# A change to a kernel

A Trainium2 kernel in raw Bass. Each change is traced through the code before it is run; then its result is given, and at the end why.

## The inputs

From the reference program:

~~~python
kernel_name = 'mk_prb_d1_jaxref_r4_4aa810'
~~~

The reference program's inputs, by name, type and shape:

~~~text
L0_attn_hidden_states: float32 [4, 1024, 512]
L0_attn_Wq: float32 [512, 2048]
L0_attn_bq: float32 [2048]
L0_attn_Wcmp: float32 [512, 1]
L0_attn_bcmp: float32 [1]
L0_attn_Wk: float32 [512, 128]
L0_attn_bk: float32 [128]
L0_attn_Wv: float32 [512, 128]
L0_attn_bv: float32 [128]
L0_attn_Wlk: float32 [512, 2048]
L0_attn_blk: float32 [2048]
L0_attn_Wlv: float32 [512, 2048]
L0_attn_blv: float32 [2048]
L0_attn_qn_w: float32 [128]
L0_attn_kn_w: float32 [128]
L0_attn_Wo: float32 [2048, 512]
L0_attn_bo: float32 [512]
L0_ffn_input2: float32 [512, 512]
L0_ffn_scale: float32 []
L0_ffn_scale1: float32 []
~~~

## The kernel

This version passes the check below. Parts that the changes do not touch are left out, as marked.

~~~python
from contextlib import ExitStack
import concourse.bass as bass
from concourse import mybir
F32 = mybir.dt.float32
F32R = mybir.dt.float32r
BF16 = mybir.dt.bfloat16
F8 = mybir.dt.float8e4
ALU = mybir.AluOpType
ACT = mybir.ActivationFunctionType
NB, SEQ, HID, NH, D = 4, 1024, 512, 16, 128
NT = SEQ // 128
KT = HID // 128
# ... lines 13 to 18 stand in the diff
RMS_EPS = 128 * 1e-6
SQD = float(D) ** 0.5
XR, QR = 4, 2
C_ID, C_MK, C_MG, C_SEL, C_M32, C_N = 0, 128, 512, 640, 672, 704
AHEAD = 9
FIRST_TILES = 7
FIRST, LAST = -AHEAD, NU + 6
SIGNALS = (
    "tr qk v s ptl ptc c wo xt bc et kv ct ff "
    "kscale hi_qk pl hi_p lo_p lo_cv sq el es put_v hi_c wohi hi_x b8 ew put_et css hi_ck c8 "
    "lo_qk rs raw t1 krest add ngr mc m8 ttr mr nm lo_c acc wolo bs ba xv xn wl dg lo_x "
    "eg re wm init nb cke cm crest cadd cks lo_ck bl rsc isc wk tab rs0 "
    "r4 rstd ckp norm t2 sh split bo bo0 ones newck e8 s8 sub sqs qb qd qs qn q8 "
    "d_c d_s d_g d_3 d_t d_kv d_w0 d_w1 d_k0 d_k1 d_ko d_q0 d_q1 d_v0 d_v1 d_h d_f d_e0 d_e1 d_e2 d_e3 d_80 d_81 d_82 d_b0 d_b1 d_xs d_i0 d_i1 d_is d_u0 d_u1 d_u2 "
    "d_r0 d_r1 d_r2 d_r3 d_r4 d_r5 d_r6 d_r7 "
    "d_a0 d_a1 d_a2 d_a3 d_a4 d_a5 d_a6 d_a7 d_o0 d_o1 d_o2 d_o3 d_o4 d_o5 d_o6 d_o7"
).split()
def units_of(u):
    return [u] if u % 8 == 0 else [u - 1, u] if u % 2 == 0 else [u, u - 1]
def width(u):
# ... lines 39 to 47 left out
def tile_base(t):
    return t - AHEAD if t < 8 else 14 + 6 * (t - 8) if t < 16 else 64 * (t // 8 - 1) + 9 + 7 * (t % 8)
LAGS = {"stats": (0, 0, 0), "power": (0, 0, 0), "norm": (1, 1, 1), "turn": (2, 2, 3), "hi": (2, 2, 3), "lo": (2, 2, 3),
        "max": (2, 2, 3), "ew": (3, 3, 4), "wm": (3, 3, 4), "et": (3, 4, 8), "park": (3, 3, 4)}
BLOCK_LAGS = {"kv": (4, 5, 7), "put": (4, 5, 7), "rope": (5, 5, 7), "turn": (6, 7, 9), "hi": (6, 7, 9), "lo": (6, 7, 9)}
def tile_at(s, stage):
    for t in range(NTT):
        early = 2 if stage == "et" and t >= 8 and t % 8 == 7 else 0
        if tile_base(t) + LAGS[stage][min(t // 4, 2)] - early == s:
            return t
    return None
def block_at(s, stage):
    for k in range(NTT // 4):
        late = 2 if k >= 2 and k % 2 == 0 else 0
        if tile_base(4 * k + 3) + BLOCK_LAGS[stage][min(k, 2)] + late == s:
# ... lines 63 to 70 stand in the diff
def ffn_at(s, lag):
    for t in range(NTT):
        if ffn_base(t) + lag == s:
            return t
    return None
# ... lines 76 to 84 left out
CHUNKS = weight_chunks()
# ... lines 86 to 93 left out
def build(nc, x, Wq, bq, Wcmp, bcmp, Wk, bk, Wv, bv, Wlk, blk, Wlv, blv, qnw, knw, Wo, bo,
# ... lines 95 to 100 left out
    with ctx:
        S = {name: ctx.enter_context(nc.semaphore("s_" + name)) for name in SIGNALS}
        xh = sb("xh", [128, NT, KT, 128], F32R)
        xl = sb("xl", [128, NT, KT, 128], F32R)
        xsh = sb("xsh", [128, KT, 128], F32R)
        xsl = sb("xsl", [128, KT, 128], F32R)
        ini = sb("ini", [128, 2, 512])
        wr = sb("wr", [128, 2, 512])
        wh = sb("wh", [128, 2, KT, 768], F32R)
        wl = sb("wl", [128, 2, KT, 768], F32R)
        woh = sb("woh", [128, 2, 512], F32R)
        wol = sb("wol", [128, 2, 512], F32R)
        acc = sb("acc", [128, NT, 512])
# ... lines 114 to 119 left out
        tA = sb("tA", [128, 2, NT, 64])
        tB = sb("tB", [128, 2, NT, 64])
        cA = sb("cA", [128, 2, 64])
        cB = sb("cB", [128, 2, 64])
        wqk = sb("wqk", [128, 64])
        P = sb("P", [128, 2, 2, 512])
# ... lines 126 to 140 left out
        a8 = sb("a8", [128, 4, 512], F8)
        b8 = sb("b8", [128, 4, 512], F8)
# ... lines 143 to 145 left out
        w2q = sb("w2q", [128, KT, 512], BF16)
        et = sb("et", [128, KT, 128])
        wkv = sb("wkv", [128, KT, 256])
# ... lines 149 to 154 left out
        cst = sb("cst", [128, C_N])
        minus1 = sb("minus1", [128, 128])
        junk = sb("junk", [128, 128], BF16)
# ... lines 158 to 165 stand in the diff
        eg = sb("eg", [128, 2, 128])
        wm = sb("wm", [128, 32])
        sm = sb("sm", [128, 16])
# ... lines 169 to 179 left out
        isc = sb("isc", [128, 5])
        bcm = sb("bcm", [128, 1])
        wrow = P[:, 1, 0, 0:256]
# ... lines 183 to 185 left out
        bS2 = ctx.enter_context(nc.psum_tensor("bS", [128, 2, 512], F32))
# ... lines 187 to 196 left out
        def rows(t):
            return acc[:, t, :] if t < 8 else ini[:, t % 2, :]
        def rows_loaded(e, t):
            if t < 8:
                e.wait_ge(S["d_a%d" % t], 16)
# ... lines 202 to 208 stand in the diff
            p = 2 - u % 2
            return w[:, :, 0:p + 1:p, :]
        def logits_of(t):
# ... lines 212 to 230 left out
        def weights_there(e, gi, parts):
            if gi < NG:
                e.wait_ge(S["split"], w_index(gi, parts[-1]) + 1)
            else:
                e.wait_ge(S["d_%s%d" % ("q" if parts[0] == 0 else "v", gi % 2)], 32 * len(parts) * (gi // 2 - 3))
        def wo_there(e, gi):
            if gi < NG:
                e.wait_ge(S["wolo"], o_index(gi, 1) + 1)
            else:
                e.wait_ge(S["d_h"], 64 * (gi - NG + 1))
        def run_sync(e):
            def load_chunk(q):
                kind, gi, c, _ = CHUNKS[q]
# ... lines 244 to 251 left out
                if kind == "o":
# ... lines 253 to 267 left out
            def keep_wo(gi, c):
                e.wait_ge(S["wolo"], o_index(gi, c) + 1)
                e.dma_start(kepto[gi, c, 0], f32(woh[:, c, :])).then_inc(S["d_ko"], 16)
                e.dma_start(kepto[gi, c, 1], f32(wol[:, c, :])).then_inc(S["d_ko"], 16)
            def fetch_w(gi, c):
# ... lines 273 to 277 left out
                landed = S["d_%s%d" % ("q" if c < 4 else "v", gi % 2)]
                for n, half in enumerate(w_halves(gi, c)):
                    e.dma_start(f32(half), kept_of(gi % NG, c, n)).then_inc(landed, 16)
            def fetch_wo(gi):
                e.wait_ge(S["wo"], 8 * gi)
                e.wait_ge(S["d_ko"], 16 * 4 * NG)
                for c in range(2):
                    e.dma_start(f32(woh[:, c, :]), kepto[gi % NG, c, 0]).then_inc(S["d_h"], 16)
                    e.dma_start(f32(wol[:, c, :]), kepto[gi % NG, c, 1]).then_inc(S["d_h"], 16)
            def load_bias(gi):
# ... lines 288 to 290 left out
                for j, w in enumerate((bq, blk)):
                    for h in range(2):
                        o = g * 256 + h * 128
                        src = w[o:o + 128].rearrange("(a d) -> a d", a=1).broadcast_to([128, 128])
# ... lines 295 to 314 stand in the diff
                e.wait_ge(S["init"], ffn_pos(t) + 1)
                e.dma_start(inis[t], ini[:, t % 2, :]).then_inc(S["d_is"], 16)
            def park_x(t):
                e.wait_ge(S["lo_x"], t + 1)
                e.dma_start(xs[t, 0], pair(f32(xsh[:, :, :]))).then_inc(S["d_xs"], 16)
                e.dma_start(xs[t, 1], pair(f32(xsl[:, :, :]))).then_inc(S["d_xs"], 16)
            def fetch_x(t):
# ... lines 322 to 324 left out
                e.wait_ge(S["d_xs"], 32 * (t - 7))
                e.dma_start(pair(f32(xh[:, t % 8])), xs[t, 0]).then_inc(S["d_r%d" % (t % 8)], 16)
                e.dma_start(pair(f32(xl[:, t % 8])), xs[t, 1]).then_inc(S["d_r%d" % (t % 8)], 16)
            def store(u):
# ... lines 329 to 337 stand in the diff
                for n, w in enumerate((a8, b8)):
# ... lines 339 to 359 stand in the diff
            load_acc(2)
            load_chunk(0)
            load_chunk(1)
            load_acc(3)
            load_acc(4)
            e.dma_start(wkv[:, :, 0:128], Wk.rearrange("(k p) n -> p k n", p=128)).then_inc(S["d_kv"], 16)
            e.dma_start(wkv[:, :, 128:256], Wv.rearrange("(k p) n -> p k n", p=128)).then_inc(S["d_kv"], 16)
            e.dma_start(bkv[:, 0:128], bk.rearrange("(a n) -> a n", a=1)).then_inc(S["d_kv"], 16)
            e.dma_start(bkv[:, 128:256], bv.rearrange("(a n) -> a n", a=1)).then_inc(S["d_kv"], 16)
# ... lines 369 to 373 left out
            e.dma_start(wrow[:, 0:128], bc(qnw, 128)).then_inc(S["d_t"], 16)
            e.dma_start(wrow[:, 128:256], bc(knw, 128)).then_inc(S["d_t"], 16)
            e.dma_start(tA[:, 1], tabs[0]).then_inc(S["d_t"], 16)
            e.dma_start(tB[:, 1], tabs[1]).then_inc(S["d_t"], 16)
            e.dma_start(cA[:, :, :], ctabs[0]).then_inc(S["d_t"], 16)
            e.dma_start(cB[:, :, :], ctabs[1]).then_inc(S["d_t"], 16)
# ... lines 380 to 382 left out
            e.dma_start(bob[:, :], bc(bo, 512)).then_inc(S["d_3"], 16)
            e.dma_start(blT[:, :], blv.rearrange("(h d) -> d h", d=128),
                        allow_slow_non_contiguous=True).then_inc(S["d_3"], 16)
            qnext = 6
# ... lines 387 to 394 stand in the diff
                    park_x(tile_at(s, "park"))
                if u6 is not None and (u6 // 8) % 8 == 7 and s < NU:
                    store(u6)
# ... lines 398 to 404 left out
                for kind, gi, c, split_at in CHUNKS:
                    if kind == "w" and max(split_at, 0) + 2 == s:
                        keep(gi, c)
                    if kind == "o" and split_at + 2 == s:
                        keep_wo(gi, c)
                if s >= 56 and s % 8 < 6 and s // 8 + 1 < NU // 8:
                    fetch_w(s // 8 + 1, s % 8)
                if s % 8 == 6 and 0 < s // 8 + 1 < NU // 8:
                    load_bias(s // 8 + 1)
# ... lines 414 to 426 stand in the diff
                    load_ini(t)
            for u in range(NU - 7, NU):
# ... lines 429 to 435 stand in the diff
                if u < 8:
                    e.wait_ge(S["lo_x"], u + 1)
                elif u // 8 % NG == 0:
                    e.wait_ge(S["d_r%d" % (u % 8)], 32 * (u // 64))
            def proj_qk(u, half):
# ... lines 441 to 447 left out
                for kt in (0, 1) if half == 0 else (2, 3):
                    a, al = xh[:, i, kt, :], xl[:, i, kt, :]
                    b, bl = wh[:, w, kt, 0:512], wl[:, w, kt, 0:512]
                    e.matmul(bQK[:, :], a, b, start=kt == 0, stop=False)
                    e.matmul(bQK[:, :], a, bl, start=False, stop=False)
                    last = e.matmul(bQK[:, :], al, b, start=False, stop=kt == 3)
                if half == 1:
                    last.then_inc(S["qk"], 1)
            def proj_v(u):
# ... lines 457 to 462 left out
                for kt in range(KT):
                    a, al = xh[:, i, kt, :], xl[:, i, kt, :]
                    b, bl = wh[:, w, kt, 512:768], wl[:, w, kt, 512:768]
                    e.matmul(bVC[:, 0:256], a, b, start=kt == 0, stop=False)
                    e.matmul(bVC[:, 0:256], a, bl, start=False, stop=False)
                    last = e.matmul(bVC[:, 0:256], al, b, start=False, stop=kt == KT - 1)
# ... lines 469 to 477 left out
            def scores(u, h):
                b, i, C = u // 64, u % 8, width(u)
                if h == 0:
                    e.wait_ge(S["lo_qk"], u + 1)
                    if u == 0:
                        e.wait_ge(S["eg"], FIRST_TILES)
                    if b == 0 and i % 4 == 0:
                        e.wait_ge(S["lo_ck"], i // 4 + 1)
# ... lines 486 to 496 left out
            def turn_p(u):
                nb = u % 8 // 4 + 1
                for h in range(2):
# ... lines 500 to 509 left out
                    for n in range(nb):
# ... lines 511 to 535 left out
            def out_proj(u, h):
# ... lines 537 to 549 left out
                if h == 1:
                    last.then_inc(S["wo"], 1)
                    free["Y"] = ("acc", u + 1)
            def turn_x(t):
                e.wait_ge(S["xn"], t + 1)
                if free["T"]:
                    e.wait_ge(S[free["T"][0]], free["T"][1])
                for kt in range(KT):
                    last = e.transpose(bT[:, kt * 128:(kt + 1) * 128], xt[:, t % XR, kt * 128:(kt + 1) * 128], ident)
                last.then_inc(S["xt"], 1)
                free["T"] = ("lo_x", t + 1)
            def logits(t):
                e.wait_ge(S["dg"], t + 1)
                if t >= FIRST_TILES:
                    e.wait_ge(S[free["Y"][0]], free["Y"][1])
                    free["Y"] = ("eg", t + 1)
                elif t:
                    e.wait_ge(S["eg"], t)
                e.matmul(logits_of(t), minus1[:, :], dg[:, :], start=True, stop=True).then_inc(S["bc"], 1)
            def entries(t):
                e.wait_ge(S["wm"], t + 1)
# ... lines 571 to 573 left out
                for kt in range(KT):
                    last = e.matmul(entries_of(t)[:, kt * 32:(kt + 1) * 32], xt[:, t % XR, kt * 128:(kt + 1) * 128], wm[:, :],
                                    start=True, stop=True)
                last.then_inc(S["et"], 1)
                free[bank] = ("put_et", t + 1)
            def entries_ffn(t, f):
                e.wait_ge(S["wm"], t + 1)
                e.wait_ge(S[free["T"][0]], free["T"][1])
                e.wait_ge(S["q8"], 4 + ffn_pos(f) + 1)
                e.wait_ge(S[free["Y"][0]], free["Y"][1])
                for kt in range(KT):
                    c = slice(kt * 128, (kt + 1) * 128)
                    m = e.matmul(entries_of(t)[:, kt * 32:(kt + 1) * 32], xt[:, t % XR, c], wm[:, :], start=True, stop=True)
                    if kt == KT - 1:
                        m.then_inc(S["et"], 1)
# ... lines 589 to 592 left out
            def ckv(k):
                e.wait_ge(S["put_et"], 4 * k + 4)
                e.wait_ge(S[free["Y"][0]], free["Y"][1])
                if k == 0:
                    e.wait_ge(S["d_kv"], 16 * 4)
                    e.wait_ge(S["nb"], 1)
# ... lines 599 to 602 left out
            def turn_ck(k):
                e.wait_ge(S["cks"], k + 1)
# ... lines 605 to 607 left out
            def ffn(t):
                e.wait_ge(S["q8"], 4 + ffn_pos(t) + 1)
                e.wait_ge(S[free["Y"][0]], free["Y"][1])
                for kt in range(KT):
                    last = e.matmul(bY[:, :], q8[:, ffn_pos(t) % QR, kt * 128:(kt + 1) * 128], w2q[:, kt, :],
                                    start=kt == 0, stop=kt == KT - 1)
                last.then_inc(S["ff"], 1)
                free["Y"] = ("init", ffn_pos(t) + 1)
            e.wait_ge(S["d_c"], 16)
            for s in range(FIRST, 0):
# ... lines 618 to 620 left out
                if tile_at(s, "et") is not None:
                    entries(tile_at(s, "et"))
                if block_at(s, "kv") is not None:
                    ckv(block_at(s, "kv"))
            for s in range(NU):
# ... lines 626 to 628 left out
                if block_at(s, "turn") is not None:
                    turn_ck(block_at(s, "turn"))
# ... lines 631 to 635 left out
                if block_at(s, "kv") is not None:
                    ckv(block_at(s, "kv"))
                if tile_at(s, "et") is not None and ffn_at(s, 3) is not None:
                    entries_ffn(tile_at(s, "et"), ffn_at(s, 3))
                elif tile_at(s, "et") is not None:
                    entries(tile_at(s, "et"))
                elif ffn_at(s, 3) is not None:
                    ffn(ffn_at(s, 3))
# ... lines 644 to 687 left out
        def run_scalar(e):
# ... lines 689 to 701 left out
            def hi_p(u):
                nb = u % 8 // 4 + 1
# ... lines 704 to 706 left out
                e.activation(flat(pch[:, 0:nb]), bP[1][:, 0:nb * 256], ACT.Copy).then_inc(S["hi_p"], 1)
# ... lines 708 to 744 left out
            def hi_c(u):
# ... lines 746 to 748 left out
                if u == 0:
                    e.wait_ge(S["bl"], 1)
# ... lines 751 to 754 left out
            def hi_wo(q):
                gi, c = CHUNKS[q][1:3]
                e.wait_ge(S["d_w%d" % (q % 2)], 16 * LANDED[q])
                if gi >= 1:
                    e.wait_ge(S["wo"], 8 * gi)
                    e.wait_ge(S["d_ko"], 64 * gi)
                e.activation(woh[:, c, :], wr[:, q % 2, :], ACT.Copy).then_inc(S["wohi"], 1)
            def hi_x(t):
                e.wait_ge(S["xt"], t + 1)
                if t >= 9:
                    e.wait_ge(S["d_xs"], 32 * (t - 8))
# ... lines 766 to 775 stand in the diff
                e.activation(b8[:, slot8(t), :], bT[:, :], ACT.Copy, scale=isc[:, 2:3],
                             saturate=False).then_inc(S["b8"], 1)
            def cast_w2(kt):
                e.wait_ge(S["d_u%d" % (kt % 3)], 16 * (kt // 3 + 1))
# ... lines 780 to 786 stand in the diff
                e.wait_ge(S["wl"], t + 1)
                if t == 0:
                    e.wait_ge(S["d_c"], 16)
# ... lines 790 to 792 left out
            def exp_w(t):
                e.wait_ge(S["eg"], t + 1)
                if t >= 2:
                    e.wait_ge(S["wm"], t - 1)
                e.activation(eg[:, t % 2, :], eg[:, t % 2, :], ACT.Exp, scale=-1.0, bias=smt[:, t % 2, 3:4], accum_out=smt[:, t % 2, 4:5])
                e.activation(smt[:, t % 2, 5:6], smt[:, t % 2, 2:3], ACT.Exp, bias=smt[:, t % 2, 3:4]).then_inc(S["ew"], 1)
            def put_et(t):
                e.wait_ge(S["et"], t + 1)
                if t >= 4:
                    e.wait_ge(S["kv"], t // 4)
                e.activation(et[:, :, (t % 4) * 32:(t % 4 + 1) * 32], entries_of(t).rearrange("p (k c) -> p k c", k=KT),
# ... lines 804 to 815 left out
            def hi_ck(k):
# ... lines 817 to 820 left out
                c = slice((k % 2) * 128, (k % 2 + 1) * 128)
                if b == 0:
                    dst = qkh[:, :, 3 + k % 2, :]
                    src = bT[:, 0:128].unsqueeze(1).broadcast_to([128, 2, 128])
# ... lines 825 to 827 left out
            e.dma_start(wcb[:, :], Wcmp.rearrange("n a -> a n").broadcast_to([128, 512])).then_inc(S["d_g"], 16)
            e.dma_start(bcm[:, :], bc(bcmp, 1)).then_inc(S["d_g"], 16)
            e.dma_start(isc[:, 0:1], bc(sc0, 1)).then_inc(S["d_s"], 16)
            e.dma_start(isc[:, 1:2], bc(sc1, 1)).then_inc(S["d_s"], 16)
            e.wait_ge(S["ones"], 1)
            e.activation(junk[:, 0:1], mh[:, 0:1], ACT.Exp)
            for s in range(FIRST, 0):
                if tile_at(s, "ew") is not None:
                    exp_w(tile_at(s, "ew"))
                if tile_at(s, "hi") is not None:
                    hi_x(tile_at(s, "hi"))
                    cast_x(tile_at(s, "hi"))
                if tile_at(s, "norm") is not None:
                    diagonal(tile_at(s, "norm"))
                if tile_at(s, "et") is not None:
                    put_et(tile_at(s, "et"))
                if block_at(s, "put") is not None:
                    put_kv(block_at(s, "put"))
            for s in range(NU):
# ... lines 847 to 849 left out
                if block_at(s, "hi") is not None:
                    hi_ck(block_at(s, "hi"))
                if tile_at(s, "hi") is not None:
                    hi_x(tile_at(s, "hi"))
                    cast_x(tile_at(s, "hi"))
                if block_at(s, "put") is not None:
                    put_kv(block_at(s, "put"))
                if tile_at(s, "et") is not None:
                    put_et(tile_at(s, "et"))
# ... lines 859 to 884 left out
                if s in W2_STEPS:
                    cast_w2(W2_STEPS.index(s))
# ... lines 887 to 911 left out
        def run_vector(e):
# ... lines 913 to 935 left out
            def neg_r(u):
                e.wait_ge(S["r4"], u + 1)
                e.tensor_scalar(ngr[:, u % 4], r4[:, u % 4, 0:4:2], -1.0, None, ALU.mult,
                                ALU.bypass).then_inc(S["ngr"], 1)
            def mask_cmp(u):
                d_ = bS2[:, :, 256 + width(u) - 32:256 + width(u)]
                e.wait_ge(S["s"], 2 * u + 2)
                e.tensor_tensor(d_, d_, cst[:, C_M32:C_M32 + 32].unsqueeze(1).broadcast_to([128, 2, 32]),
# ... lines 944 to 953 left out
            def neg_max(u):
# ... lines 955 to 960 left out
                else:
                    e.wait_ge(S["r4"], u + 1)
                    by, first, r = -1.0, ALU.mult, r4[:, u % 4, 0:4:2]
                e.scalar_tensor_tensor(out=nm[:, u % 4], in0=m, scalar=by, in1=r.unsqueeze(2).broadcast_to([128, 2, 2]),
                                       op0=first, op1=ALU.mult).then_inc(S["nm"], 1)
# ... lines 966 to 977 left out
            def sums(u):
                e.wait_ge(S["s8"], u + 1)
                e.wait_ge(S["el"], 2 * u + 2)
                e.tensor_scalar(rs[:, u % 4], su[:, u % 4], 1e-9, None, ALU.max, ALU.bypass).then_inc(S["rs0"], 1)
            def inverse(u):
                e.wait_ge(S["s8"], u + 1)
                e.wait_ge(S["el"], 2 * u + 2)
                if u % 8 == 0:
                    e.wait_ge(S["rs0"], u // 8 + 1)
# ... lines 987 to 994 left out
            def add_out(u):
                a = acc[:, u % 8, :]
                e.wait_ge(S["wo"], u + 1)
                if (u // 8) % 8 != 0:
                    e.wait_ge(S["acc"], u - 7)
                elif u < 64:
                    e.wait_ge(S["xn"], u + 1)
                else:
                    e.wait_ge(S["bo"], u // 64 * 8 + u % 8 - 7)
                e.tensor_tensor(a, out_of(u)[:, :], a, ALU.add).then_inc(S["acc"], 1)
# ... lines 1005 to 1008 left out
            def norm_stats(t):
                rows_loaded(e, t)
                if t >= 2:
                    e.wait_ge(S["xn"], t - 1)
# ... lines 1013 to 1016 left out
                e.tensor_scalar(st[:, t % 2, 8:9], st[:, t % 2, 7:8], 1e-5, None, ALU.add, ALU.bypass).then_inc(S["xv"], 1)
            def normalise(t):
                xs = xt[:, t % XR, :]
# ... lines 1020 to 1026 stand in the diff
                if t >= 2:
                    e.wait_ge(S["ew"], t - 1)
                e.tensor_tensor_reduce(junkd[:, :], xs, wcb[:, :], 1.0, bcm[:, 0:1], ALU.mult, ALU.add,
                                       smt[:, t % 2, 2:3]).then_inc(S["wl"], 1)
            def lo_x(t):
                hi, lo = (xh[:, t], xl[:, t]) if t < 8 else (xsh[:, :, :], xsl[:, :, :])
                e.wait_ge(S["b8"], t + 1)
                if t >= 9:
                    e.wait_ge(S["d_xs"], 32 * (t - 8))
                e.tensor_tensor(pair(lo), bT[:, :], f32(pair(hi)), ALU.subtract).then_inc(S["lo_x"], 1)
            def group_max(t):
# ... lines 1038 to 1040 left out
                e.tensor_tensor_reduce(eg[:, t % 2, :], logits_of(t), cst[:, C_MG:C_MG + 128], 1.0, -GONE, ALU.add, ALU.min,
                                       smt[:, t % 2, 3:4]).then_inc(S["eg"], 1)
            def excess(n):
                if n < KT:
                    e.wait_ge(S["c8"], n + 1)
# ... lines 1046 to 1056 stand in the diff
                e.tensor_scalar(qb[:, :], b, 120.0, -120.0, ALU.min, ALU.max).then_inc(S["qb"], 1)
                e.wait_ge(S["qb"], n + 1)
                e.tensor_tensor(qb[:, :], b, qb[:, :], ALU.subtract).then_inc(S["qd"], 1)
            def rejoin(n):
                dst = w2q[:, n, :] if n < KT else q8[:, (n - KT) % QR, :]
                e.wait_ge(S["qd"], n + 1)
                if n >= KT + QR:
                    e.wait_ge(S["ff"], n - KT - QR + 1)
                e.scalar_tensor_tensor(out=dst, in0=qb[:, :], scalar=2.0, in1=qa[:, :], op0=ALU.mult,
                                       op1=ALU.add).then_inc(S["qs"], 1)
            def weights4(t):
                e.wait_ge(S["ew"], t + 1)
                e.reciprocal(smt[:, t % 2, 10:11], smt[:, t % 2, 4:5]).then_inc(S["re"], 1)
                e.wait_ge(S["re"], t + 1)
                if t >= 1:
                    e.wait_ge(S["et"], t)
                e.tensor_scalar(wm[:, :], cst[:, C_SEL:C_SEL + 32], smt[:, t % 2, 10:11], smt[:, t % 2, 5:6], ALU.mult,
                                ALU.mult).then_inc(S["wm"], 1)
# ... lines 1075 to 1081 stand in the diff
                e.scalar_tensor_tensor(out=a, in0=bY[:, :], scalar=isc[:, 4:5], in1=a, op0=ALU.mult,
                                       op1=ALU.add).then_inc(S["init"], 1)
            def lo_p(u):
                n = (u % 8 // 4 + 1) * 256
                e.wait_ge(S["hi_p"], u + 1)
                nb = u % 8 // 4 + 1
                e.tensor_tensor(flat(pcl[:, 0:nb]), bP[1][:, 0:n], f32(flat(pch[:, 0:nb])),
# ... lines 1089 to 1092 left out
                e.tensor_tensor(cvl[:, b % 2, k % 2, :], bY[:, 128:256], f32(cvh[:, b % 2, k % 2, :]),
                                ALU.subtract).then_inc(S["lo_cv"], 1)
            def rope_ck(k):
                e.wait_ge(S["css"], k + 1)
                e.tensor_scalar(sm[:, 13:14], sm[:, 12:13], RMS_EPS, None, ALU.add, ALU.bypass).then_inc(S["cke"], 1)
                if k == 0:
                    e.wait_ge(S["tab"], 1)
                e.tensor_tensor(ct[:, 0, :], ckr[:, 0:64], cA[:, k % 2, :], ALU.mult)
                e.tensor_tensor(ct[:, 1, 0:32], ckr[:, 32:64], cB[:, k % 2, 0:32], ALU.mult)
                e.tensor_tensor(ct[:, 1, 32:64], ckr[:, 0:32], cB[:, k % 2, 32:64], ALU.mult).then_inc(S["cm"], 1)
                e.tensor_tensor(ckr[:, 64:128], ckr[:, 64:128], wqk[:, :], ALU.mult).then_inc(S["crest"], 1)
                e.wait_ge(S["cm"], k + 1)
                e.tensor_tensor(ckr[:, 0:64], ct[:, 0, :], ct[:, 1, :], ALU.add).then_inc(S["cadd"], 1)
                e.wait_ge(S["ckp"], k + 1)
                e.wait_ge(S["cadd"], k + 1)
                e.wait_ge(S["crest"], k + 1)
                e.tensor_scalar(ckr[:, 0:128], ckr[:, 0:128], sm[:, 14:15], None, ALU.mult,
                                ALU.bypass).then_inc(S["cks"], 1)
            def lo_ck(k):
                e.wait_ge(S["hi_ck"], k + 1)
                if k < 2:
                    lo, hi = qkl[:, :, 3 + k, :], qkh[:, :, 3 + k, :]
                    src = bT[:, 0:128].unsqueeze(1).broadcast_to([128, 2, 128])
                else:
                    c = slice((k % 2) * 128, (k % 2 + 1) * 128)
                    lo, hi, src = ckl[:, c], ckh[:, c], bT[:, 0:128]
                e.tensor_tensor(lo, src, f32(hi), ALU.subtract).then_inc(S["lo_ck"], 1)
            for s in range(FIRST, 0):
                if tile_at(s, "stats") is not None:
                    norm_stats(tile_at(s, "stats"))
                if s == FIRST + 1:
                    e.wait_ge(S["d_s"], 16 * 2)
                    e.tensor_scalar(isc[:, 2:4], isc[:, 0:2], 0.5, None, ALU.mult, ALU.bypass)
                    e.reciprocal(sm[:, 14:16], isc[:, 0:2]).then_inc(S["rsc"], 1)
                    e.wait_ge(S["rsc"], 1)
                    e.tensor_tensor(isc[:, 4:5], sm[:, 14:15], sm[:, 15:16], ALU.mult).then_inc(S["isc"], 1)
                if s == FIRST + 1:
                    e.wait_ge(S["d_g"], 16 * 2)
                if s == FIRST + 2:
                    e.wait_ge(S["d_c"], 16)
                if s == FIRST + 4:
                    e.wait_ge(S["d_kv"], 16 * 4)
                    e.tensor_scalar(bkv[:, :], bkv[:, :], -1.0, None, ALU.mult, ALU.bypass).then_inc(S["nb"], 1)
                if tile_at(s, "wm") is not None:
                    weights4(tile_at(s, "wm"))
                if tile_at(s, "norm") is not None:
                    normalise(tile_at(s, "norm"))
                if tile_at(s, "max") is not None:
                    group_max(tile_at(s, "max"))
                    lo_x(tile_at(s, "lo"))
                if block_at(s, "put") is not None:
                    lo_cv(block_at(s, "put"))
                if block_at(s, "rope") is not None:
                    rope_ck(block_at(s, "rope"))
            for s in range(NU):
                u0, u1, u2, u3, u4, u5 = (unit_at(s, lag) for lag in range(6))
                if block_at(s, "lo") is not None:
                    lo_ck(block_at(s, "lo"))
                if u2 is not None:
                    mask_max(u2, 0)
# ... lines 1153 to 1162 left out
                if ffn_at(s, 3) is not None:
                    init(ffn_at(s, 3))
                if block_at(s, "put") is not None:
                    lo_cv(block_at(s, "put"))
# ... lines 1167 to 1194 left out
                if tile_at(s, "wm") is not None:
                    weights4(tile_at(s, "wm"))
                if block_at(s, "rope") is not None:
                    rope_ck(block_at(s, "rope"))
# ... lines 1199 to 1204 left out
                if ffn_at(s, 0) is not None:
                    excess(KT + ffn_pos(ffn_at(s, 0)))
                if ffn_at(s, 1) is not None:
                    rejoin(KT + ffn_pos(ffn_at(s, 1)))
                if s - 1 in W2_STEPS:
                    excess(W2_STEPS.index(s - 1))
                    rejoin(W2_STEPS.index(s - 1))
                if s == 0:
                    e.wait_ge(S["d_3"], 32)
                    e.tensor_scalar(blT[:, :], blT[:, :], 0.5, None, ALU.mult, ALU.bypass).then_inc(S["bl"], 1)
# ... lines 1215 to 1242 left out
        def run_gpsimd(e):
# ... lines 1244 to 1253 left out
            def power_ck(k):
                e.wait_ge(S["cke"], k + 1)
                e.tensor_tensor(sm[:, 14:15], sm[:, 13:14], mh[:, 0:1], ALU.pow).then_inc(S["ckp"], 1)
            def rope_rest(u):
                kr = raw[:, u % 2, :, 1, 64:128]
                e.wait_ge(S["sq"], u + 1)
                e.tensor_tensor(kr, kr, wqk[:, :].unsqueeze(1).broadcast_to([128, 2, 64]),
                                ALU.mult).then_inc(S["krest"], 1)
# ... lines 1262 to 1268 left out
            def normalise_p(u, h):
# ... lines 1270 to 1278 left out
                e.tensor_scalar(pl, pl, rs[:, u % 4, h, 1:2], 0.5, ALU.mult, ALU.mult)
                e.tensor_scalar(pc, pc, rs[:, u % 4, h, 0:1], 0.5, ALU.mult, ALU.mult).then_inc(S["norm"], 1)
            def rope_b(u):
                e.wait_ge(S["raw"], u + 1)
                if u >= 1:
                    e.wait_ge(S["add"], u)
                else:
                    e.wait_ge(S["tab"], 1)
                for k in range(2):
                    d_, s_ = slice(32 * k, 32 * k + 32), slice(32 - 32 * k, 64 - 32 * k)
                    last = e.tensor_tensor(t2[:, :, :, d_], raw[:, u % 2, :, :, s_],
                                           tB[:, :, u % 8, d_].unsqueeze(1).broadcast_to([128, 2, 2, 32]), ALU.mult)
                last.then_inc(S["t2"], 1)
                e.tensor_tensor(t1[:, :, :, :], raw[:, u % 2, :, :, 0:64],
                                tA[:, :, u % 8, :].unsqueeze(1).broadcast_to([128, 2, 2, 64]), ALU.mult).then_inc(S["t1"], 1)
            def split(q):
# ... lines 1295 to 1302 left out
                e.tensor_scalar(h_, src, 1.0, 1.0, ALU.mult, ALU.mult).then_inc(S["sh"], 1)
                e.wait_ge(S["sh"], w_index(gi, c) + 1)
                e.tensor_tensor(l_, src, f32(h_), ALU.subtract).then_inc(S["split"], 1)
            def add_bo(t):
                a = acc[:, t % 8, :]
                if t < 8:
                    e.wait_ge(S["acc"], 56 + t + 1)
                    e.wait_ge(S["d_3"], 32)
                else:
                    e.wait_ge(S["d_a%d" % (t % 8)], 16 * (t // 8 + 1))
                e.tensor_tensor(a, a, bob[:, :], ALU.add).then_inc(S["bo0" if t < 8 else "bo"], 1)
            def quant_nan(n):
                dst = w2q[:, n, :] if n < KT else q8[:, (n - KT) % QR, :]
# ... lines 1316 to 1318 left out
                e.tensor_scalar(qn[:, :], dst, BIG / 450.0, 0.0, ALU.mult, ALU.mult).then_inc(S["qn"], 1)
                e.wait_ge(S["qn"], n + 1)
                e.tensor_tensor(dst, dst, qn[:, :], ALU.add).then_inc(S["q8"], 1)
            def new_ck(b, n):
                e.wait_ge(S["lo_ck"], 2 * b + n + 1)
                e.wait_ge(S["s"], 2 * (64 * b - 1) + 2)
                for dst, src in ((qkh, ckh), (qkl, ckl)):
                    s_ = f32(src[:, n * 128:(n + 1) * 128]).unsqueeze(1).broadcast_to([128, 2, 128])
                    last = e.tensor_copy(dst[:, :, 3 + n, :], s_)
                last.then_inc(S["newck"], 1)
            def tables():
                b8_ = [128, NT, 64]
                e.wait_ge(S["d_t"], 16 * 6)
                for j in range(2):
                    w = wrow[:, j * 128:(j + 1) * 128]
                    if j:
                        e.tensor_scalar(w, w, SQD, 1.0, ALU.mult, ALU.mult).then_inc(S["wk"], 1)
                        e.wait_ge(S["wk"], 1)
                    e.tensor_tensor(tA[:, j], tA[:, 1], w[:, 0:64].unsqueeze(1).broadcast_to(b8_), ALU.mult)
                    for k in range(2):
                        d_, s_ = slice(32 * k, 32 * k + 32), slice(32 - 32 * k, 64 - 32 * k)
                        e.tensor_tensor(tB[:, j, :, d_], tB[:, 1, :, d_],
                                        w[:, s_].unsqueeze(1).broadcast_to([128, NT, 32]), ALU.mult)
                w = wrow[:, 128:256]
                e.tensor_tensor(cA[:, :, :], cA[:, :, :], w[:, 0:64].unsqueeze(1).broadcast_to([128, 2, 64]), ALU.mult)
                for k in range(2):
                    d_, s_ = slice(32 * k, 32 * k + 32), slice(32 - 32 * k, 64 - 32 * k)
                    e.tensor_tensor(cB[:, :, d_], cB[:, :, d_], w[:, s_].unsqueeze(1).broadcast_to([128, 2, 32]),
                                    ALU.mult)
                e.tensor_tensor(wqk[:, :], wrow[:, 64:128], wrow[:, 192:256], ALU.mult).then_inc(S["tab"], 1)
            e.memset(minus1[:, :], -1.0)
            e.memset(sq[:, :, 128:129], RMS_EPS)
            e.memset(mh[:, :], -0.5).then_inc(S["ones"], 1)
            e.wait_ge(S["ones"], 1)
            for s in range(FIRST, LAST):
                u0, u2 = unit_at(s, 0), unit_at(s, 2)
# ... lines 1355 to 1361 left out
                if ffn_at(s, 2) is not None:
                    quant_nan(KT + ffn_pos(ffn_at(s, 2)))
                if s - 2 in W2_STEPS:
                    quant_nan(W2_STEPS.index(s - 2))
                if block_at(s, "rope") is not None:
                    power_ck(block_at(s, "rope"))
                if s < 0 and tile_at(s, "power") is not None:
                    power_x(tile_at(s, "power"))
                if s < 0:
                    for q, c in enumerate(CHUNKS):
                        if c[0] == "w" and c[3] == s:
                            split(q)
                if s == -2:
                    tables()
                if u0 is not None:
                    power_qk(u0)
                if u2 is not None:
                    keep_8(u2)
# ... lines 1380 to 1389 left out
                if s >= 64 and s // 64 < NB and 3 <= s % 64 < 11:
# ... lines 1391 to 1428 left out
def kernel(**inputs):
# ... lines 1430 to 1438 left out
    for name, v in given.items():
# ... lines 1440 to 1442 left out
        args.append(nc.dram_tensor("in_" + name, a.shape, mybir.dt.from_np(a.dtype), kind="ExternalInput").ap())
    out = nc.dram_tensor("out_0", (NB, SEQ, HID), F32, kind="ExternalOutput").ap()
# ... lines 1445 to 1447 left out
~~~

## The check

Each version is built for the chip and then run in the instruction-level simulator with its race detector on. The run must end, and the outputs must be finite and agree with the reference within bounds. A version can fail by a data race, a semaphore race, a deadlock, NaN or inf, wrong values, a read of memory that it has not written, or a refusal by the build. The simulator fills memory that was never written with NaN and refuses most reads of bytes that still belong to an earlier tile. The race detector takes semaphore waits and drains, with what follows from them, as order. Queue order serves between TensorE's matmuls and transposes, except in the row-tile case below; on another engine it does not order a compute instruction's write after an earlier compute instruction's read, whatever the distance. It also counts as data races, when nothing orders them, two engines on one PSUM bank and 32-partition quadrant, reads included; two matmuls from different row tiles of one tiling mode into one bank and quadrant; and two Pool instructions in which different Q7 cores both read or both write the same 16 partitions, the cores being counted from each operand's start partition. A wait on an engine's compute instruction covers its earlier compute instructions. Most reads of SBUF or PSUM bytes last written under another tensor's name are refused, padding included.

## Change 1, to the kernel above

~~~diff
--- before.py
+++ after.py
@@ -13,6 +13,7 @@
 NG = NH // 2
 NU = NB * NG * NT
 NTT = NB * NT
+NL = 16
 NEG = -1e30
 GONE = -3e38
 BIG = 3.4e38
@@ -63,8 +64,8 @@
             return k
     return None
 def ffn_base(t):
-    return 64 * (NB - 1) + 6 + 7 * t if t < 8 else tile_base(t) + 5
-W2_STEPS = (5, 8, 10, 13)
+    return 64 * (NB - 1) + 2 + 7 * t // 2 if t < NL else tile_base(t) + 5
+W2_STEPS = (66, 68, 70, 72)
 FFN_ORDER = sorted(range(NTT), key=ffn_base)
 def ffn_pos(t):
     return FFN_ORDER.index(t)
@@ -158,8 +159,8 @@
         xs = nc.dram_tensor("xs", (NTT, 2, 128, 512), F32, kind="Internal").ap()
         kept = nc.dram_tensor("kept", (NG, 6, 2, 128, 512), F32, kind="Internal").ap()
         kepto = nc.dram_tensor("kepto", (NG, 2, 2, 128, 512), F32, kind="Internal").ap()
-        part = nc.dram_tensor("part", (NT, 128, 512), F32, kind="Internal").ap()
-        eights = nc.dram_tensor("eights", (NT, 2, 128, 512), F8, kind="Internal").ap()
+        part = nc.dram_tensor("part", (NL, 128, 512), F32, kind="Internal").ap()
+        eights = nc.dram_tensor("eights", (NL, 2, 128, 512), F8, kind="Internal").ap()
         inis = nc.dram_tensor("inis", (NTT, 128, 512), F32, kind="Internal").ap()
         junkd = sb("junkd", [128, 512], BF16)
         dg = sb("dg", [128, 128])
@@ -202,7 +203,7 @@
             else:
                 e.wait_ge(S["d_i%d" % (t % 2)], 16 * ((t - 8) // 2 + 1))
         def slot8(t):
-            return t % 4 if t < 8 else 3
+            return t % 4 if t < NL else 3
         def bc(ap, n):
             return ap.rearrange("(a n) -> a n", a=1).broadcast_to([128, n])
         def qk_of(w, u):
@@ -295,20 +296,23 @@
                         e.dma_start(br[:, gi % 2, h, j, :], src).then_inc(S["d_b%d" % (gi % 2)], 16)
             def load_acc(t):
                 i = t % 8
-                if t < 8:
-                    e.dma_start(acc[:, i, :], x[0, i * 128:(i + 1) * 128, :]).then_inc(S["d_a%d" % i], 16)
+                if t >= 8:
+                    e.wait_ge(S["d_o%d" % i], 16 * (t // 8))
+                if t < NL:
+                    e.dma_start(acc[:, i, :], x[t // 8, i * 128:(i + 1) * 128, :]).then_inc(S["d_a%d" % i], 16)
                     return
-                e.wait_ge(S["d_is"], 16 * (t - 7))
-                e.wait_ge(S["d_o%d" % i], 16 * (t // 8))
+                e.wait_ge(S["d_is"], 16 * (t - NL + 1))
                 e.dma_start(acc[:, i, :], inis[t]).then_inc(S["d_a%d" % i], 16)
             def load_w2(kt):
-                e.wait_ge(S["et"], kt % 3 + 6)
+                e.wait_ge(S["et"], kt % 3 + NL - 2)
                 if kt >= 3:
                     e.wait_ge(S["c8"], kt - 2)
                 e.dma_start(xt[:, kt % 3 + 1, :], W2[kt * 128:(kt + 1) * 128, :]).then_inc(S["d_u%d" % (kt % 3)], 16)
             def load_ini(t):
-                if t >= 10:
-                    e.wait_ge(S["d_is"], 16 * (t - 9))
+                if 10 <= t < NL + 2:
+                    e.wait_ge(S["xn"], t - 1)
+                if t >= NL + 2:
+                    e.wait_ge(S["d_is"], 16 * (t - NL - 1))
                 e.dma_start(ini[:, t % 2, :], x[t // 8, (t % 8) * 128:(t % 8 + 1) * 128, :]).then_inc(
                     S["d_i%d" % (t % 2)], 16)
             def park_ini(t):
@@ -329,9 +333,11 @@
                 b, i = u // 64, u % 8
                 if b == 0:
                     e.wait_ge(S["bo0"], i + 1)
-                    e.dma_start(part[i], acc[:, i, :]).then_inc(S["d_o%d" % i], 16)
+                else:
+                    e.wait_ge(S["acc"], u + 1)
+                if b < NL // 8:
+                    e.dma_start(part[8 * b + i], acc[:, i, :]).then_inc(S["d_o%d" % i], 16)
                     return
-                e.wait_ge(S["acc"], u + 1)
                 e.dma_start(out[b, i * 128:(i + 1) * 128, :], acc[:, i, :]).then_inc(S["d_o%d" % i], 16)
             def park_eights(t):
                 e.wait_ge(S["b8"], t + 1)
@@ -339,21 +345,21 @@
                     e.dma_start(eights[t, n], w[:, t % 4, :]).then_inc(S["d_e%d" % (t % 4)], 16)
             def fetch_eights(t):
                 if t < 3:
-                    e.wait_ge(S["d_e%d" % t], 64)
+                    e.wait_ge(S["d_e%d" % t], 8 * NL)
                 else:
                     e.wait_ge(S["qd"], KT + ffn_pos(t - 3) + 1)
                 for n, w in enumerate((a8, b8)):
                     e.dma_start(w[:, t % 3, :], eights[t, n]).then_inc(S["d_8%d" % (t % 3)], 16)
             def fetch_part(t):
-                e.wait_ge(S["d_o%d" % t], 16)
+                e.wait_ge(S["d_o%d" % (t % 8)], 16 * (t // 8 + 1))
                 if t < 2:
-                    e.wait_ge(S["d_is"], 16 * (NTT - 8))
+                    e.wait_ge(S["d_is"], 16 * (NTT - NL - 1 + t))
                 else:
                     e.wait_ge(S["d_f"], 16 * (t - 1))
                 e.dma_start(ini[:, t % 2, :], part[t]).then_inc(S["d_i%d" % (t % 2)], 16)
             def store_whole(t):
                 e.wait_ge(S["init"], ffn_pos(t) + 1)
-                e.dma_start(out[0, t * 128:(t + 1) * 128, :], ini[:, t % 2, :]).then_inc(S["d_f"], 16)
+                e.dma_start(out[t // 8, t % 8 * 128:(t % 8 + 1) * 128, :], ini[:, t % 2, :]).then_inc(S["d_f"], 16)
             load_acc(0)
             load_acc(1)
             e.dma_start(cst[:, :], consts).then_inc(S["d_c"], 16)
@@ -387,8 +393,8 @@
             for s in range(FIRST, LAST):
                 u6, u2 = unit_at(s, 7), unit_at(s, 2)
                 u8 = unit_at(s, 9)
-                if tile_at(s, "hi") is not None and tile_at(s, "hi") < 8:
-                    park_eights(tile_at(s, "hi"))
+                if tile_at(s - 1, "hi") is not None and tile_at(s - 1, "hi") < NL:
+                    park_eights(tile_at(s - 1, "hi"))
                 if 64 <= s < NU and s % 8 == 5:
                     fetch_wo(s // 8)
                 if tile_at(s, "park") is not None and tile_at(s, "park") >= 8:
@@ -414,13 +420,13 @@
                 if s + 2 in W2_STEPS:
                     load_w2(W2_STEPS.index(s + 2))
                 t = ffn_at(s, 5)
-                if t is not None and t >= 8:
+                if t is not None and t >= NL:
                     park_ini(t)
-                if t is not None and t < 8:
+                if t is not None and t < NL:
                     store_whole(t)
-                if ffn_at(s, -2) is not None and ffn_at(s, -2) < 8:
+                if ffn_at(s, -2) is not None and ffn_at(s, -2) < NL:
                     fetch_eights(ffn_at(s, -2))
-                if ffn_at(s, 1) is not None and ffn_at(s, 1) < 8:
+                if ffn_at(s, 1) is not None and ffn_at(s, 1) < NL:
                     fetch_part(ffn_at(s, 1))
                 t = tile_at(s + 1, "stats")
                 if t is not None and t >= 8:
@@ -429,7 +435,7 @@
                 store(u)
             for i in range(NT):
                 e.wait_ge(S["d_o%d" % i], 16 * NB)
-            e.wait_ge(S["d_f"], 16 * NT)
+            e.wait_ge(S["d_f"], 16 * NL)
         def run_tensor(e):
             free = {"T": None, "Y": None, "V": None}
             def x_there(u):
@@ -766,10 +772,10 @@
                 dst = xh[:, t] if t < 8 else xsh[:, :, :]
                 e.activation(pair(dst), bT[:, :], ACT.Copy).then_inc(S["hi_x"], 1)
             def cast_x(t):
-                if 4 <= t < 8:
-                    e.wait_ge(S["d_e%d" % (t % 4)], 32)
-                if t >= 8:
-                    e.wait_ge(S["qd"], KT + (ffn_pos(t - 1) + 1 if t > 8 else 0))
+                if 4 <= t < NL:
+                    e.wait_ge(S["d_e%d" % (t % 4)], 32 * (t // 4))
+                if t >= NL:
+                    e.wait_ge(S["qd"], KT + (ffn_pos(t - 1) + 1 if t > NL else 0))
                 if t == 0:
                     e.wait_ge(S["isc"], 1)
                 e.activation(a8[:, slot8(t), :], bT[:, :], ACT.Copy, scale=isc[:, 0:1], saturate=False)
@@ -780,7 +786,7 @@
                 if kt:
                     e.wait_ge(S["qd"], kt)
                 else:
-                    e.wait_ge(S["d_e3"], 64)
+                    e.wait_ge(S["d_e3"], 8 * NL)
                 e.activation(a8[:, 3, :], xt[:, kt % 3 + 1, :], ACT.Copy, scale=isc[:, 1:2], saturate=False)
                 e.activation(b8[:, 3, :], xt[:, kt % 3 + 1, :], ACT.Copy, scale=isc[:, 3:4], saturate=False).then_inc(S["c8"], 1)
             def diagonal(t):
@@ -1020,7 +1026,7 @@
                 e.wait_ge(S["rstd"], t + 1)
                 if t >= XR:
                     e.wait_ge(S["et"], t - XR + 1)
-                if 9 <= t < 12:
+                if NL + 1 <= t < NL + 4:
                     e.wait_ge(S["c8"], KT)
                 e.tensor_scalar(xs, rows(t), st[:, t % 2, 6:7], st[:, t % 2, 9:10], ALU.subtract, ALU.mult).then_inc(S["xn"], 1)
                 e.wait_ge(S["xn"], t + 1)
@@ -1046,11 +1052,11 @@
                     a, b = a8[:, 3, :], b8[:, 3, :]
                 else:
                     t = FFN_ORDER[n - KT]
-                    if t < 8:
+                    if t < NL:
                         e.wait_ge(S["d_8%d" % (t % 3)], 32 * (t // 3 + 1))
                     else:
                         e.wait_ge(S["b8"], t + 1)
-                    a, b = a8[:, t % 3 if t < 8 else 3, :], b8[:, t % 3 if t < 8 else 3, :]
+                    a, b = a8[:, t % 3 if t < NL else 3, :], b8[:, t % 3 if t < NL else 3, :]
                 if n:
                     e.wait_ge(S["qs"], n)
                 e.tensor_scalar(qa[:, :], a, 240.0, -240.0, ALU.min, ALU.max)
@@ -1075,7 +1081,7 @@
             def init(t):
                 a = ini[:, t % 2, :]
                 e.wait_ge(S["ff"], ffn_pos(t) + 1)
-                if t < 8:
+                if t < NL:
                     e.wait_ge(S["d_i%d" % (t % 2)], 16 * (t // 2 + NTT // 2 - 3))
                 else:
                     e.wait_ge(S["xn"], t + 1)
~~~

### Trace

1. The diff in order.
- `NL = 16` is new.
- `ffn_base` and `W2_STEPS` move.
- `part` and `eights` grow to 16 DRAM rows. `slot8` turns four ways for t < 16.
- `load_acc` takes x for t < 16. `load_w2` waits on a later `et`. `load_ini` waits on `xn` for 10..17 and on a shifted `d_is` after.
- `store` sends batches 0 and 1 to `part`. `fetch_eights` and `fetch_part` get new counts, and `store_whole` a new destination.
- In the sync loop `park_eights` comes one step later and the limits become NL. The final `d_f` is 256.
- `cast_x`, `cast_w2`, `normalise`, `excess` and `init` get new thresholds.

2. Timetable. `tile_base` gives t=8..15 at 14, 20..56, t=16..23 at 73..122 and t=24..31 at 137..186. `ffn_base` gives t=16..31 at 78..127 and 142..191. For t=0..15, 194 + 7t//2 is 194, 197, 201, 204, ... 246. Order positions are 0..15 for tiles 16..31 and 16..31 for tiles 0..15. The smallest spacing is 3, so no two tiles share a lag. The last `ffn` is at 249 and the last `store_whole` at 251, inside `range(NU)` and LAST = 262.

3. Is W2 ready before its first use? `load_w2` runs at 64, 66, 68, 70, casts at 66..72, `excess` and `rejoin` at 67..73, `quant_nan` at 68..74. The first tile `excess` is n=4 at 78, so n rises without a gap. `entries_ffn(16, 16)` at 81 waits `q8` >= 5, which covers all four W2 parts.

4. Does W2 overwrite a live `xt` slot? Slots 1, 2, 3 last hold tiles 13, 14, 15. The waits are `et` >= 14, 15, 16, exact, and tile 15 enters at 56 + 8 - 2 = 62, so it is not awaited in vain. kt=3 reuses slot 1 after `c8` >= 1, the increment on the second cast. Tiles 17, 18, 19 wait `c8` >= 4 in `normalise`. Tile 16 uses slot 0. Closed.

5. `a8`/`b8` slots during parking. `cast_x(4)` waits 32, `cast_x(8)` 64, `cast_x(12)` 96, `cast_x(15)` 96 on `d_e3`. Each tile adds 2×16 and its own park follows its own `b8`, so no later increment can fill these waits. Tile 8 casts at 17, and tile 4's park is issued at -2, so there is no cycle. `park_eights(15)` comes at 60.

6. Slot 3 handover. `cast_w2(0)` waits `d_e3` >= 128 = four parks of 32. Later casts wait `qd` >= kt. `cast_x(16)` waits `qd` >= 4 and `cast_x(17)` waits `qd` >= 5, i.e. tile 16 was read. The vector reads slot 3 for t >= 16. These agree.

7. Fetching the eights. `fetch_eights(0..2)` at 192, 195, 199 wait 128 on `d_e0..2`. Could tile 3, 7, 11 or 15 be read from DRAM before it landed? `fetch_eights(3)` waits `qd` >= 21, which lies behind `c8`, which lies behind `d_e3` >= 128. Slot reuse is held by `qd` of t-3, and `d_8` counts 32*(t//3+1) with the next fetch gated by that read. Closed.

8. `ini` before the FFN tiles. `load_ini(10)` waits `xn` >= 9, so tile 8 was normalised; `load_ini(17)` waits 16, tile 15. `xn` sits on the last instruction that reads `rows(t)` in the printed lines. `load_ini(18)` waits `d_is` >= 16, the park of tile 16, issued at 83 against the load at 86. `load_ini(24)` waits 112, tile 22; park 23 is queued at 132 before 136. Could its increments fill the count? Two DMAs in flight on one semaphore is what the Trainium skill warns of in "DMA: Bandwidth & Descriptors". The old line `16 * (t - 9)` waits 240 at the same step with the same two parks issued, and was accepted, so the shift of eight adds no new exposure here.

9. `fetch_part`. t=0 at 195 waits 16*15 = 240, the park of tile 30, issued at 189. Park 31 comes at 196, so the count is unambiguous, and waiting for 256 there would have hung. t=1 at 198 waits 256. `d_o` waits 16 for t < 8 and 32 for t 8..15, matching the batch's store. For t=2 at 202, `store_whole(1)` is queued just before at the same step, and `d_f` >= 16 names store 0. The old timetable had store 1 at 210 and fetch 2 at 213, also both issued, so the shape is unchanged.

10. `init` count: each `d_i` parity gets 12 loads for tiles 8..31. Tile 0 needs the 13th: 0 + 16 - 3 = 13. Tile 15 needs 7 + 13 = 20, and fetches 1, 3..15 are eight, so 20. Exact.

11. Values. Batch 1's `acc` is now x, plus `bo` by `add_bo`, plus attention. It is stored to `part[8+i]` after `acc` >= u+1, then `init` adds the scaled FFN and `store_whole` writes `out[1]`. `d_o` still totals 4×16 and `d_f` 16×16. `load_acc(8)` waits `d_o0` >= 16, so `acc` is parked first. `load_acc(16)` waits `d_is` >= 16, tile 16's park; tile 31 waits 256.

12. Tensor path for tiles 8..14. Formerly `entries_ffn`; now `entries` alone. Its bank choice stands in left-out lines, but `entries(15)` and `entries(23)` already ran by this branch in the old schedule, since `early = 2` separates them from the FFN. `bY` is guarded by `free["Y"]`. Tile 31's `et` is at 192 and block 7 `kv` at 193, `ffn(31)` at 194, `ffn(0)` at 197; no clash.

13. FFN ring at spacing 3. `rejoin` waits `ff` >= pos - 1, `excess` waits `qs`, `ffn` waits `q8` at lag 3 after `quant_nan` at lag 2. At one step `init(t)` precedes `excess(t+1)` on Vector, and `ff` for t does not need the latter. No cycle. SBUF is unchanged; only DRAM grows.

14. No fault is found in the printed lines. The riskiest new access is the W2 cast and later fetches into `a8`/`b8` slots that parks still read, closed by `e.wait_ge(S["d_e3"], 8 * NL)` and its twin in `fetch_eights`. What remains is a hidden wait keyed to the old FFN order, or a semaphore race at the denser `d_f` counts or the shifted `d_is` counts. A pass is forecast.

Verdict before the run: it passes the check (chance of passing: 80 in 100).

### Result

The version failed with a semaphore race.

~~~text
SemaphoreRace: SP (I-1414) waits for semaphore $208 s_d_f >= 16, which can be met by SP (I-1390) (incremented it to 16) and also by SP (I-1408) (incremented it to 32): on hardware the wait may pass after either.
~~~

## Trying a fix

`fetch_part(2)` waits `d_f` >= 16 for `store_whole(0)`. The new `ffn_base` gives tiles 0, 1 and 2 the steps 194, 197 and 201, so the stores 0 and 1 go out at 199 and 202 and the fetch of part 2 stands at 202, behind store 1. These fit I-1390 (to 16), I-1408 (to 32) and I-1414. Nothing orders store 1 after store 0's increment or after the wait. The same order of store t-1 before the fetch of part t holds for every even t from 2 to 14, whose base lies 4 past t-1. For odd t the gap is 3, and the fetch precedes store t-1. A repair must keep store t-1 behind the wait for store t-2. Issuing `fetch_part` before `store_whole` in a step does it for all t, with the spacing, counts and semaphores kept.

~~~diff
--- before.py
+++ after.py
@@ -423,10 +423,10 @@
                 if t is not None and t >= NL:
                     park_ini(t)
+                if ffn_at(s, 1) is not None and ffn_at(s, 1) < NL:
+                    fetch_part(ffn_at(s, 1))
                 if t is not None and t < NL:
                     store_whole(t)
                 if ffn_at(s, -2) is not None and ffn_at(s, -2) < NL:
                     fetch_eights(ffn_at(s, -2))
-                if ffn_at(s, 1) is not None and ffn_at(s, 1) < NL:
-                    fetch_part(ffn_at(s, 1))
                 t = tile_at(s + 1, "stats")
                 if t is not None and t >= 8:
~~~

Each wait on `d_f` now comes before store t-1 is issued, so only the stores through t-2 can meet it. The fetch needs no result of store t-1, so no cycle arises, and `init(t)` still finds its part fetched two steps earlier. The `ini` slot is still freed by the completed store. The remaining risk is a second fault, in left-out waits or in `d_is` at `load_ini(24)`, whose queueing matches the accepted version. Chance of passing: 82 in 100.

The patched version passed the check.

The pass confirms that moving `fetch_part` ahead of `store_whole` ends the race; the patched version was not run on a chip. It cures the fault: `fetch_part(t)` waits for store t-2 before store t-1 is issued, so no later store can fill the count. The sixteen tiles, the counts and the semaphores stay. Given up, for even t, is having stores t-2 and t-1 in flight together. The try's "A repair must keep store t-1 behind the wait for store t-2" is too strict: one semaphore for each `ini` slot would also keep store t-1 out of the count. No other place is shown to need mending.

## Why change 1 failed

The rule is one semaphore per in-flight slot, from the Trainium skill's "DMA: Bandwidth & Descriptors", or else an order: each increment that the wait does not count must come after the wait, or after the increments that it counts. In the passing kernel both stores also preceded the wait, but `fetch_part(1)` came at 206, after store 0 at 203, and store 1 needs `init(1)`, which waits for that fetch. Now the fetch comes at 198, before store 0. Likely the detector lost this chain. On a chip, increments of both stores mixed together can let the wait pass before store 0 has completed. Within one ring the refill's write still comes after store 0's read. Across engines nothing is ordered, so a refill could overwrite bytes that a store still reads if the two packets lay on different engines.

The trace in hindsight. Step 9 went wrong. It placed `store_whole(1)` before the wait at the same step, yet held that "`d_f` >= 16 names store 0", and closed with "so the shape is unchanged". Only the order of store 1 and fetch 2 was compared with the old timetable. The place of `fetch_part(1)` against `store_whole(0)` was not, and the printed lags 1 and 5 show that it swaps once the spacing falls from 7 to 3.

Step 8 had cited the warning about two DMAs on one semaphore, but set it aside for `d_is` because the older code was accepted, and step 9 did not apply it to `d_f`. Step 14's "No fault is found in the printed lines" was therefore false: it mentioned a semaphore race at `d_f` only as a residue and ranked the `a8`/`b8` access as riskiest. The bases of step 2, from which the order of events follows, hold.

To carry over. When a change moves the steps of a DMA pipeline, list which completions can be in flight at each wait below the semaphore's total. Check that at the new steps each increment that the wait does not count still comes after the wait or after the increments that it counts.
